# A change to a kernel

A Trainium2 kernel in raw Bass. Each change is traced through the code before it is run; then its result is given, and at the end why.

## The inputs

From the reference program:

~~~python
kernel_name = 'mk_seq_preln_d2_jaxref_r4_89e0f9'
~~~

The reference program's inputs, by name, type and shape:

~~~text
L0_attn_x: float32 [2, 4096, 512]
L0_attn_in_proj_w: float32 [512, 2048]
L0_attn_conv_w: float32 [1024, 1, 4]
L0_attn_conv_b: float32 [1024]
L0_attn_x_proj_w: float32 [1024, 160]
L0_attn_dt_proj_w: float32 [128, 1024]
L0_attn_dt_proj_b: float32 [1024]
L0_attn_out_proj_w: float32 [1024, 512]
L0_attn_A_log: float32 [1024, 16]
L0_attn_D_param: float32 [1024]
L0_ffn_factors: float32 [8, 512, 512]
L0_ffn_bias: float32 [512]
L1_attn_Wq: float32 [512, 512]
L1_attn_Wk: float32 [512, 512]
L1_attn_Wv: float32 [512, 512]
L1_attn_Wo: float32 [512, 512]
L1_attn_rms_w: float32 [512]
L1_ffn_ln_gamma: float32 [512]
L1_ffn_ln_beta: float32 [512]
L1_ffn_spline_bases: float32 [64, 8, 16]
L1_ffn_spline_slopes: float32 [64, 8, 16]
L1_ffn_output_scale: float32 [64]
~~~

## The kernel

This version passes the check below. Parts that the changes do not touch are left out, as marked.

~~~python
import numpy as np
import concourse.bass as bass
from concourse import mybir
from contextlib import ExitStack
F32 = mybir.dt.float32
F32R = mybir.dt.float32r
BF16 = mybir.dt.bfloat16
I32 = mybir.dt.int32
ALU = mybir.AluOpType
ACT = mybir.ActivationFunctionType
AX = mybir.AxisListType
P = 128
T = 512
# ... lines 14 to 17 left out
def wait(eng, sem, value):
    if not isinstance(value, int) or value > 0:
        eng.wait_ge(sem, value)
class Ring:
    def __init__(self, order, full, taken):
        self.order, self.full, self.taken = order, full, taken
        self.at = {use: q for q, (use, _) in enumerate(order)}
        self.per = {e: sum(1 for _, x in order if x == e) for e in taken}
    def bank(self, use):
        return self.at[use] % 2
    def filled(self, use, period):
# ... lines 29 to 37 left out
        sem, value = self.emptied(self.order[q + len(self.order)][0], period)
        return sem, value - self.per[self.order[q + len(self.order)][1]]
def mamba_block(nc, x, in_w, chan, xproj_w, dt_w, out_w, eye, tokmask, x1):
    BATCH, SEQ, HID = x.shape
    INTER = in_w.shape[1] // 2
    NSTATE = (xproj_w.shape[1] - dt_w.shape[0]) // 2
    RANK = dt_w.shape[0]
    KB = HID // P
    G = INTER // P
# ... lines 47 to 49 left out
    UP = 2 * NQ
    SP_ = RANK + 2 * NSTATE
# ... lines 52 to 54 left out
    TB = 4
# ... lines 56 to 59 left out
    with ctx:
        def sb(name, shape, dt=F32):
            return ctx.enter_context(nc.sbuf_tensor(name, shape, dt))
        def ps(name, shape):
            return ctx.enter_context(nc.psum_tensor(name, shape, F32))
        def sem(name):
            return ctx.enter_context(nc.semaphore(name))
        w_in = sb("w_in", [P, KB, 2 * INTER])
        w_xp = sb("w_xp", [P, G, SP_])
        w_dt = sb("w_dt", [P, INTER])
        w_out = sb("w_out", [P, G, HID])
        ch = sb("ch", [P, G, 7 + NSTATE])
        ident = sb("ident", [P, P])
        skip_w = sb("skip_w", [P, G, 64])
# ... lines 74 to 76 left out
        dts = sb("dts", [P, 2, T])
        xnT = sb("xnT", [P, KB, T])
        hid = [sb(f"hid{i}", [P, T + 3]) for i in range(2)]
        hist = sb("hist", [P, BATCH, G, 3])
        u = [sb(f"u{i}", [P, G, T]) for i in range(2)]
        gate = sb("gate", [P, G, T])
# ... lines 83 to 103 left out
        Y = [ps(f"Y{r}", [P, T]) for r in range(2)]
        PJ = [ps(f"PJ{i}", [P, T]) for i in range(2)]
# ... lines 106 to 110 left out
        conv_done, u_ready, gate_ready = sem("conv_done"), sem("u_ready"), sem("gate_ready")
# ... lines 112 to 114 left out
        bc_stored, sp_steps, pe_steps = sem("bc_stored"), sem("sp_steps"), sem("pe_steps")
# ... lines 116 to 119 left out
        z_ready, sum_done, y_ready = sem("z_ready"), sem("sum_done"), sem("y_ready")
        res_loaded = [sem(f"res_loaded{i}") for i in range(2)]
        x1_ready = sem("x1_ready")
        x1_stored = [sem(f"x1_stored{i}") for i in range(2)]
# ... lines 124 to 126 left out
        def uses(name, *which):
            return [((name, j), "dve" if name == "out" else "act") for j in which]
        two = (0, 1)
# ... lines 130 to 158 stand in the diff
        def periods(eng, body):
            for b in range(BATCH):
                body(0, b, b, b == 0, False)
# ... lines 162 to 167 left out
        def _(sp):
            def held(sem_, value):
                wait(sp, sem_, value)
                sp.sem_inc(sp_steps, 1)
            for cols, loaded in ((slice(0, INTER), w_hid_loaded), (slice(INTER, 2 * INTER), w_loaded)):
                for m in range(KB):
                    sp.dma_start(w_in[:, m, cols], in_w[m * P:(m + 1) * P, cols]).then_inc(loaded, 16)
            sp.dma_start(w_xp[:], xproj_w.rearrange("(g p) n -> p g n", p=P)).then_inc(w_loaded, 16)
# ... lines 176 to 196 left out
            def body(i, b, c, first, last):
                i_prev, b_prev, c_prev = (i, 0, c - 1) if b else (i - 1, 1, c - 1)
                i_next, b_next = (i + 1, 0) if b else (i, 1)
                for k in range(U):
# ... lines 201 to 218 left out
                    if not first:
# ... lines 220 to 227 left out
                        if k == 11:
                            store_x1(i_prev, b_prev, c_prev, 2)
                        if k == 12:
# ... lines 231 to 237 stand in the diff
            for j in range(NT):
                load_res(NI - 1, 1, NCH - 1, j)
                store_x1(NI - 1, 1, NCH - 1, j)
            for j in range(2):
                sp.wait_ge(x1_stored[j], 16 * 2 * NCH)
        @block.gpsimd
        def _(pool):
# ... lines 245 to 248 left out
            def ln_power(c_next, half):
                wait(pool, stats_ready, 2 * c_next + half + 1)
                nc.gpsimd.tensor_tensor(rstd[:], ve[:], minus_half[:, 0:2], ALU.pow).then_inc(rstd_ready, 1)
            def ssm_power(c_next):
                wait(pool, ssq_ready, c_next + 1)
                nc.gpsimd.tensor_tensor(rssm.rearrange("p j n -> p (j n)"), ssq.rearrange("p j n -> p (j n)"),
                                        minus_half[:], ALU.pow).then_inc(rssm_ready, 1)
            def spread_b(c_next, nq):
                pool.wait_ge(ssm_ready, c_next + 1)
# ... lines 258 to 292 left out
        def _(act):
            act.dma_start(xt[:], x_v[0, 0, :, 0:2, :]).then_inc(x_loaded, 16)
            act.dma_start(ch[:], chan).then_inc(small_loaded, 16)
            act.dma_start(ident[:], eye).then_inc(small_loaded, 16)
# ... lines 297 to 302 left out
            for r in range(2):
                rows = slice(64 * r, 64 * r + 64)
# ... lines 305 to 307 left out
            def take(ring_, use, period, out, part=P):
                act.wait_ge(ring_.full, ring_.filled(use, period))
                nc.scalar.copy(out, PJ[ring_.bank(use)][0:part, :]).then_inc(ring_.taken["act"], 1)
            def take_x(ring_, j, period):
                act.wait_ge(ring_.full, ring_.filled(("xT", j), period))
                nc.scalar.copy(xnT[:, :, j * P:(j + 1) * P],
                               PJ[ring_.bank(("xT", j))][:].rearrange("p (k t) -> p k t", k=KB)
                               ).then_inc(ring_.taken["act"], 1)
            def take_hid(ring_, m, period, c_next, slot):
# ... lines 317 to 323 stand in the diff
            def silu_u(c_next, slot, h):
                act.wait_ge(conv_done, c_next * G + (h + 1) * G // 2)
                part = u[slot][:, h * G // 2:(h + 1) * G // 2, :]
                nc.scalar.activation(part, part, ACT.Silu).then_inc(u_ready, 1)
            def square(ring_, n, period):
                act.wait_ge(ring_.full, ring_.filled(("xp", n), period))
                bank = PJ[ring_.bank(("xp", n))][:, 0:2 * SP_].rearrange("p (j n) -> p j n", j=2)
                nc.scalar.activation(ssm_sq[:, 2 * n:2 * n + 2, :], bank, ACT.Square).then_inc(sq_ready, 1)
                nc.scalar.copy(ssm[:, 2 * n:2 * n + 2, :], bank).then_inc(ring_.taken["act"], 1)
            def turned(ring_, period):
                act.wait_ge(ring_.full, ring_.filled(("turn", 0), period))
                nc.scalar.copy(by_block(dtnT[:]), PJ[ring_.bank(("turn", 0))][:].rearrange(
                    "p (b q) -> p b q", b=TB)).then_inc(ring_.taken["act"], 1)
                act.wait_ge(ring_.full, ring_.filled(("turn", 1), period))
                nc.scalar.copy(by_block(cT), PJ[ring_.bank(("turn", 1))][0:NSTATE, :].rearrange(
                    "p (b q) -> p b q", b=TB)).then_inc(ring_.taken["act"], 1)
            def dt_bias(ring_, p, period):
                for gi in range(2):
                    use = (f"dt{p}", gi)
                    act.wait_ge(ring_.full, ring_.filled(use, period))
                    nc.scalar.activation(dt[p % 2][:, gi, :], PJ[ring_.bank(use)][:], ACT.Identity,
                                         bias=ch[:, 2 * p + gi, 6:7]).then_inc(ring_.taken["act"], 1)
# ... lines 346 to 370 left out
            def body(i, b, c, first, last):
                nc.scalar.preload_act_table_set(EXP_LN_SET)
                def late(k):
                    if k in GATE_AT:
                        m = GATE_AT[k]
                        if m >= 6:
                            wait(act, y_ready, c * G)
                            take_gate(steady, m, c)
                        elif not last:
                            wait(act, y_ready, c * G + 2 * (m // 2) + 2)
                            take_gate(steady, m, c)
                        else:
                            act.drain().then_inc(steady.taken["act"], 1)
                    if k in HID_AT:
                        if last:
# ... lines 386 to 406 stand in the diff
                    if k == K_TURN and not last:
                        turned(steady, c)
                def long_piece(k):
                    if k in (5, 8):
                        half = slice(0, G // 2) if k == 5 else slice(G // 2, G)
                        nc.scalar.activation(gate[:, half, :], gate[:, half, :], ACT.Silu).then_inc(gate_ready, 1)
# ... lines 413 to 419 left out
                for k in range(U):
                    p, nq, gi = k // UP, k % UP // 2, k % 2
                    for n in range(4):
                        if k % UP == 0 and n == 0:
                            wait(act, dt_ready, PAIRS * c + p + 1)
# ... lines 425 to 432 stand in the diff
            periods(act, body)
        @block.vector
        def _(dve):
            def ln_stats(c_next, half):
                wait(dve, x_loaded, 16 * (2 * c_next + half + 1))
# ... lines 438 to 443 left out
                nc.vector.tensor_scalar(ve[:], mv[:, :, 1], 1.0, LN_EPS, ALU.mult, ALU.add).then_inc(stats_ready, 1)
            def ln_apply(c_next, half):
                wait(dve, rstd_ready, 2 * c_next + half + 1)
                for j in range(2):
                    last_ = nc.vector.tensor_scalar(xt[:, j, :], xt[:, j, :], mv[:, j, 0:1], rstd[:, j:j + 1],
# ... lines 449 to 455 stand in the diff
                dve.drain()
                dve.wait_ge(s_, v)
                nc.vector.tensor_copy(hist[:, b_next, m, :], h_[:, T:T + 3])
# ... lines 459 to 466 stand in the diff
                nc.vector.tensor_reduce(ssq[:, :, 0], ssm_sq[:, :, 0:RANK], AX.X, ALU.add)
                nc.vector.tensor_reduce(ssq[:, :, 1:3], ssm_sq[:, :, RANK:].rearrange("p j (q n) -> p j q n", q=2),
                                        AX.X, ALU.add)
                dve.drain()
                nc.vector.tensor_scalar(ssq[:, :, 0], ssq[:, :, 0], 1.0 / RANK, SSM_EPS, ALU.mult, ALU.add)
                nc.vector.tensor_scalar(ssq[:, :, 1:3], ssq[:, :, 1:3], 1.0 / NSTATE, SSM_EPS, ALU.mult, ALU.add)
                dve.drain().then_inc(ssq_ready, 1)
            def ssm_norm(ring_, period, c_next):
                wait(dve, rssm_ready, c_next + 1)
# ... lines 476 to 484 left out
            def dt_floor(ring_, p, period):
                s_, v = ring_.emptied((f"dt{p}", 1), period)
                dve.wait_ge(s_, v)
                nc.vector.tensor_scalar_min(dts[:], dt[p % 2][:], 30.0).then_inc(dt_min, 1)
            def dt_max(p, n):
                dve.wait_ge(dt_log, n + 1)
                nc.vector.tensor_tensor(dt[p % 2][:], dt[p % 2][:], dts[:], ALU.max).then_inc(dt_ready, 1)
# ... lines 492 to 498 stand in the diff
                wait(dve, res_loaded[j % 2], 16 * (c_prev * 2 + j // 2 + 1))
                nc.vector.tensor_tensor(res[:, j % 2, :], PJ[ring_.bank(("out", j))][:], res[:, j % 2, :], ALU.add
                                        ).then_inc(x1_ready, 1)
                dve.wait_ge(x1_ready, c_prev * NT + j + 1)
                dve.sem_inc(ring_.taken["dve"], 1)
            def y_out(p, c, slot):
                wait(dve, gate_ready, 2 * c + p // 2 + 1)
                dve.wait_ge(sum_done, c * U + UP * (p + 1))
                for r in range(2):
                    nc.vector.tensor_tensor(u[slot][:, 2 * p + r, :], Y[r][:], gate[:, 2 * p + r, :], ALU.mult
                                            ).then_inc(y_ready, 1)
# ... lines 510 to 567 left out
        def _(pe):
            def bank_of(ring_, use, period):
                sem_, value = ring_.before(use, period)
                wait(pe, sem_, value)
                return PJ[ring_.bank(use)]
            def turn_x(ring_, j, period, c_next):
                if j % 2 == 0:
                    wait(pe, xn_ready, 2 * c_next + j // 2 + 1)
                bank = bank_of(ring_, ("xT", j), period)
                for kb in range(KB):
                    last_ = nc.tensor.transpose(bank[:, kb * P:(kb + 1) * P], xt[:, j % 2, kb * P:(kb + 1) * P], ident[:])
                last_.then_inc(ring_.full, 1)
            def project(ring_, use, period, lo):
                bank = bank_of(ring_, use, period)
                for kb in range(KB):
# ... lines 583 to 596 stand in the diff
                for j in range(NT):
                    last_ = nc.tensor.transpose(bank[:, j * P:(j + 1) * P], ssm[:, j, 0:RANK], ident[:])
                last_.then_inc(ring_.full, 1)
                bank = bank_of(ring_, ("turn", 1), period)
                for j in range(NT):
                    last_ = nc.tensor.transpose(bank[0:NSTATE, j * P:(j + 1) * P], ssm[:, j, RANK + NSTATE:], ident[:])
                last_.then_inc(ring_.full, 1)
            def dt_proj(ring_, p, period):
                if p == 0:
                    pe.wait_ge(*ring_.emptied(("turn", 0), period))
                for gi in range(2):
                    bank = bank_of(ring_, (f"dt{p}", gi), period)
                    lo = (2 * p + gi) * P
                    nc.tensor.matmul(bank[:], w_dt[:, lo:lo + P], dtnT[:], start=True, stop=True).then_inc(ring_.full, 1)
            def turn_dtu(ring_, p, n, period):
                wait(pe, dtu_ready, n + 1)
# ... lines 613 to 619 stand in the diff
                    last_ = nc.tensor.matmul(bank[:], u[slot][:, g, j * P:(j + 1) * P], w_out[:, g, :],
                                             start=(g == 0), stop=(g == G - 1))
                return last_
            def b_product(k):
                nq, gi = k % UP // 2, k % 2
                for tb in range(TB):
                    for i in range(4):
                        rows = slice(32 * i, 32 * i + 32)
                        last_ = nc.tensor.matmul(BU[:, i * T:(i + 1) * T].rearrange("p (t b n) -> p b t n", b=TB, n=4)[:, tb], dtuT[rows, gi, tb, :],
                                                 spread[rows, nq, tb].rearrange("p t n -> p (t n)"),
                                                 start=True, stop=True, tile_position=(32 * i, 0))
                last_.then_inc(dbu_ready, 1)
            def skip_product(p, slot):
# ... lines 633 to 639 stand in the diff
                    for r in range(2):
                        rows = slice(64 * r, 64 * r + 64)
                        for gi in range(2):
                            last_ = nc.tensor.matmul(
                                Y[r][y_rows(r, gi), :], ident[rows, rows], s[(k_even + gi) % SLOTS][rows, n, :],
                                start=False, stop=(n == 3 and k_even % UP == UP - 2),
                                tile_position=(64 * r, y_rows(r, gi).start))
                last_.then_inc(sum_done, 1)
            pe.wait_ge(small_loaded, 48)
            for j in range(NT):
                turn_x(ahead, j, 0, 0)
            pe.wait_ge(ahead.taken["act"], NT)
            pe.wait_ge(w_hid_loaded, 16 * KB)
# ... lines 653 to 660 stand in the diff
                project(ahead, ("gate", m), 0, INTER + m * P)
            turn_dtu(ahead, 0, 0, 0)
            for m in (4, 5):
                project(ahead, ("gate", m), 0, INTER + m * P)
            pe.wait_ge(ahead.taken["act"], ahead.per["act"])
            pe.wait_ge(consts_ready, 2)
            def body(i, b, c, first, last):
                def sums(k):
# ... lines 669 to 672 left out
                    if k_even % UP == 0 and part == 0:
                        wait(pe, y_ready, c * G + 2 * (k_even // UP))
                        pe.sem_inc(pe_steps, 1)
                        skip_product(k_even // UP, b)
                    pe.wait_ge(z_ready, c * 2 * U + 2 * k - 1 if part == 0 else c * 2 * U + 2 * (k - 1))
                    pe.sem_inc(pe_steps, 1)
                    y_sum(k_even, part)
                def passed():
                    pe.drain().then_inc(steady.full, 1)
                def before(k):
# ... lines 683 to 692 stand in the diff
                def main(k):
                    if k in GATE_AT:
                        m = GATE_AT[k]
                        if m >= 6 or not last:
# ... lines 697 to 699 left out
                    if k in OUT_AT:
# ... lines 701 to 704 left out
                        else:
                            pe.wait_ge(y_ready, (c - 1) * G + G // 2 * (part + 1))
                            bank = PJ[steady.bank(("out", j))]
                            if part == 0:
                                bank_of(steady, ("out", j), c)
# ... lines 710 to 717 stand in the diff
                        else:
                            if k == 13:
# ... lines 720 to 726 stand in the diff
                        if p:
                            pe.wait_ge(*steady.emptied((f"tr{p}", 1), c))
                        elif not first:
                            pe.wait_ge(*steady.emptied(("tr0", 1), c - 1))
                    if k < UP and k % 2 == 0:
# ... lines 732 to 745 stand in the diff
                pe.wait_ge(z_ready, NCH * 2 * U - 1 + part)
                y_sum(U - 2, part)
            pe.wait_ge(y_ready, G * NCH)
            for j in range(NT):
                if j >= 2:
                    pe.wait_ge(after.taken["dve"], j - 1)
                for part in range(2):
                    last_ = out_proj(PJ[after.bank(("out", j))], j, part, 1)
                last_.then_inc(after.full, 1)
def blocks_after(nc, x1, w, out):
    BATCH, SEQ, HID = x1.shape
    KB = HID // P
    RANKS = w["factors"].shape[0]
    TILES = BATCH * SEQ // P
    HEADS, HD = 16, 32
    HG = HEADS * HD // P
# ... lines 762 to 765 left out
    RMS_EPS = 1e-5
# ... lines 767 to 770 left out
    with ctx:
        def sb(name, shape, dt=F32):
            return ctx.enter_context(nc.sbuf_tensor(name, shape, dt))
        def sem(name):
            return ctx.enter_context(nc.semaphore(name))
# ... lines 776 to 778 left out
        ident = sb("ident2", [P, P])
        ones = sb("ones", [P, P])
# ... lines 781 to 807 left out
        vv = [sb(f"vv{i}", [P, HID]) for i in range(2)]
        kd = [sb(f"kd{i}", [P, HID]) for i in range(2)]
        qTs = sb("qTs", [P, HG, P])
        qdT = sb("qdT", [P, HG, P])
        kTs = sb("kTs", [P, HG, P])
        scm = sb("scm", [P, 4, HG, P])
        w_part = [x2_all[:], scm[:].rearrange("p r g n -> p r (g n)")]
        w_sum = qk_all[:]
# ... lines 816 to 822 stand in the diff
        rrms = [sb(f"rrms{i}", [P, 1]) for i in range(2)]
        aTs = [sb(f"aTs{i}", [P, KB, P], F32R) for i in range(2)]
        x3 = [sb(f"x3_{i}", [P, HID]) for i in range(2)]
        x3n = [sb(f"x3n{i}", [P, HID]) for i in range(2)]
# ... lines 827 to 839 left out
        ohx = [sb(f"ohx{i}", [P, NTILE + DS]) for i in range(2)]
        ln = {n: (sb(f"st_{n}", [P, 6]), sb(f"mv_{n}", [P, 2]), sb(f"sd_{n}", [P, 1]), sb(f"rd_{n}", [P, 1]))
# ... lines 842 to 848 stand in the diff
        taken = {n: sem(f"taken_{n}") for n, _ in USES}
        def bank(name):
            return banks[AT[name] % 8]
        def num(t):
            return t[1] if t[0] is None else t[0] * 4 + t[1]
# ... lines 854 to 874 left out
        high_ready = {n: sem(f"high_ready_{n}") for n in ("xT", "x2T", "aT")}
        names = ("w_loaded2", "part_loaded0", "part_loaded1", "part_used", "setup_dve", "setup_act", "setup_pool", "setup_pe",
                 "xa_ready", "x1b_ready", "x2_ready", "xb_ready", "rot_parts", "qk_ready", "kd_ready", "qd_ready",
# ... lines 878 to 884 stand in the diff
        ohx_stored = [sem(f"ohx_stored{i}") for i in range(2)]
        var_ready = {n: sem(f"var_ready_{n}") for n in ln}
# ... lines 887 to 898 left out
        def _(sp):
            def held(sem_, value):
                wait(sp, sem_, value)
                sp.sem_inc(sp_steps, 1)
# ... lines 903 to 982 left out
        def _(act):
# ... lines 984 to 994 left out
            nc.scalar.copy(sign_b[:], banks[0][:]).then_inc(S["setup_act"], 1)
            def take(name, a, dst, view=lambda p: p[:]):
                act.wait_ge(filled[name], num(a) + 1)
                nc.scalar.copy(dst, view(bank(name))).then_inc(taken[name], 1)
            def take_high(name, a, parts):
                act.wait_ge(filled[name], num(a) + 1)
                nc.scalar.copy(parts[0][:].rearrange("p k n -> p (k n)"), bank(name)[:]).then_inc(high_ready[name], 1)
            def root(n, a, lag):
                wait(act, var_ready[n], num(a) + 1)
                nc.scalar.activation(ln[n][2][:], ln[n][1][:, 1:2], ACT.Sqrt, bias=LN_EPS).then_inc(sd_ready[n], 1)
            flat = "p (k n) -> p k n"
            def body(t):
                if valid(back(t, 1)):
                    a = back(t, 1)
                    wait(act, filled["ffn"], num(a))
                    take_high("xT", a, xaT)
                if valid(back(t, 2)):
                    a = back(t, 2)
                    wait(act, filled["v"], num(a))
                    take_high("x2T", a, xbT)
                if valid(back(t, 5)):
# ... lines 1016 to 1023 stand in the diff
                    act.wait_ge(filled["qT"], num(a) + 1)
                    nc.scalar.copy(qTs[:].rearrange("p k n -> p (k n)"), bank("qT")[:]).then_inc(qt_copied, 1)
                    take("kT", a, kTs[:].rearrange("p k n -> p (k n)"))
# ... lines 1027 to 1030 left out
                if valid(back(t, 2)):
                    a = back(t, 2)
                    s_ = a[1] % 2
                    wait(act, filled["kT"], num(a) - 1)
# ... lines 1035 to 1037 left out
                    wait(act, filled["at"], num(a) - 1)
# ... lines 1039 to 1041 left out
                if valid(back(t, 5)):
                    a = back(t, 5)
                    wait(act, S["xf_ready"], num(a) + 1)
                    wait(act, S["scored"], num(a) - 1)
# ... lines 1046 to 1060 stand in the diff
            dve.wait_ge(S["w_loaded2"], 16 * 16)
            dve.wait_ge(S["setup_pool"], 1)
            nc.vector.tensor_reduce(smean[:], tab[:, 1, :].rearrange("a (j g) -> a j g", g=GRID), AX.X, ALU.add
# ... lines 1064 to 1098 left out
            def norm(n, a, x_, dst, done):
# ... lines 1100 to 1102 left out
                nc.vector.tensor_scalar(dst, x_, ln[n][1][:, 0:1], ln[n][3][:], ALU.subtract, ALU.mult).then_inc(done, 1)
            def low(name, a, parts):
                dve.wait_ge(high_ready[name], num(a) + 1)
# ... lines 1106 to 1111 stand in the diff
                xs = ohx[s_][:, NTILE:NTILE + DS]
                dve.wait_ge(S["sg_ready"], num(a) + 1)
                nc.vector.tensor_tensor(pr[:], sg[s_][:], sign_b[:], ALU.mult)
# ... lines 1115 to 1151 left out
            def body(t):
                s5, s3, s2, s1, s4 = back(t, 5), back(t, 3), back(t, 2), back(t, 1), back(t, 4)
                if valid(s1):
                    low("xT", s1, xaT)
                if valid(s5):
                    stats("c", x3[s5[1] % 2][:])
# ... lines 1158 to 1164 stand in the diff
                    wait(dve, filled["at"], num(s3))
                    nc.vector.tensor_tensor(qdT[:].rearrange("p k n -> p (k n)"), bank("qT")[:],
                                            q_dec[:].rearrange("p k n -> p (k n)"), ALU.mult).then_inc(taken["qT"], 1)
# ... lines 1168 to 1178 left out
                if valid(t):
                    wait(dve, filled["xT"], num(t) - 1)
# ... lines 1181 to 1186 left out
                    nc.vector.scalar_tensor_tensor(x2[s1[1] % 4][:], bank("ffn")[:], float(RANKS) ** -0.5,
                                                   x1t[s1[1] % 2][:], ALU.mult, ALU.add)
# ... lines 1189 to 1223 left out
                    nc.vector.scalar_tensor_tensor(x3[s_][:], bank("wo")[:], rrms[s_][:], x2[s4[1] % 4][:],
                                                   ALU.mult, ALU.add).then_inc(taken["wo"], 1)
# ... lines 1226 to 1236 left out
        def _(pe):
# ... lines 1238 to 1242 left out
            def free(name, t):
                before = user_before(name, t)
                if before is not None:
                    pe.wait_ge(taken[before[0]], num(before[1]) + 1)
                return bank(name)
            def turn(name, t, src):
                b_ = free(name, t)
                for k in range(KB):
                    last_ = nc.tensor.transpose(b_[:, k * P:(k + 1) * P], src[:, k * P:(k + 1) * P], ident[:])
                last_.then_inc(filled[name], 1)
            def product(name, t, src, n):
                b_ = free(name, t)
# ... lines 1255 to 1259 left out
                last_.then_inc(filled[name], 1)
            def body(t):
                s1, s2, s3, s4 = back(t, 1), back(t, 2), back(t, 3), back(t, 4)
                if valid(s1):
                    pe.wait_ge(S["xa_ready"], num(s1) + 1)
                    turn("xT", t, xa[s1[1] % 2])
                if valid(s2):
# ... lines 1267 to 1274 stand in the diff
                    turn("kT", t, qk[s3[1] % 2][:, 1, :])
                if valid(s1):
                    pe.wait_ge(taken["xT"], num(s1) + 1)
                    product("ffn", t, xaT, "f")
                if valid(s2):
                    pe.wait_ge(taken["x2T"], num(s2) + 1)
                    for name in ("q", "k", "v"):
                        product(name, t, xbT, name)
                if valid(s3):
                    pe.wait_ge(qt_copied, num(s3) + 1)
                    pe.wait_ge(taken["kT"], num(s3) + 1)
                    for r in range(4):
                        free(f"sc{r}", t)
                    for g in range(HG):
                        for r in range(4):
                            rows = slice(HD * r, HD * r + HD)
                            last_ = nc.tensor.matmul(bank(f"sc{r}")[:, g * P:(g + 1) * P], kTs[rows, g, :],
                                                     qTs[rows, g, :], start=True, stop=True,
                                                     tile_position=(HD * r, 0))
# ... lines 1294 to 1300 stand in the diff
                    pe.wait_ge(S["kd_ready"], num(s3) + 1)
                    pe.wait_ge(taken["v"], num(s3) + 1)
                    b_ = free("kvu", t)
                    for g in range(HG):
                        cols = slice(g * P, (g + 1) * P)
                        last_ = nc.tensor.matmul(b_[:, cols], kd[s_][:, cols], vv[s_][:, cols],
                                                 start=(g == 0), stop=(g == HG - 1), skip_group_check=True)
                    last_.then_inc(filled["kvu"], 1)
                    pe.wait_ge(taken["qT"], num(s3) + 1)
                    if s3[0] is not None or s3[1] >= 2:
                        pe.wait_ge(S["kv_ready"], num(s3) - 1)
# ... lines 1312 to 1325 stand in the diff
        finish(nc, out_v, ohx_d, dict(
            R=w_part, od=decay[:].rearrange("p r g n -> p r (g n)"),
            eq=x1t[0][:].rearrange("p (t g) -> p t g", g=GRID), prod=qk_all, banks=banks,
            ident=ident, ones=ones, tab=tab, grid16=grid16, acc=acc,
# ... lines 1330 to 1334 left out
def finish(nc, out_v, ohx_d, buf, NTILE, DS, GRID, TILES):
    N = 4
    R, od, eq, prod, banks = buf["R"], buf["od"], buf["eq"], buf["prod"], buf["banks"]
    oq, ident, ones, tab, grid16 = buf["oq"], buf["ident"], buf["ones"], buf["tab"], buf["grid16"]
    acc, ext_T, ext_diag, ext = buf["acc"], buf["ext_T"], buf["ext_diag"], buf["ext"]
    ohTs, e, rdn, v16, gi, gf, gt, bsel, ssel = (buf[n] for n in (
# ... lines 1341 to 1343 left out
        def sem(name):
            return ctx.enter_context(nc.semaphore(name))
# ... lines 1346 to 1485 left out
def constants():
# ... lines 1487 to 1493 left out
    full = np.where(diff[None] >= 0, r[:, None, None] ** np.maximum(diff, 0)[None], 0.0)
# ... lines 1495 to 1513 left out
def kernel(**inputs):
# ... lines 1515 to 1544 left out
    x1 = nc.dram_tensor("x1", shape, F32, kind="Internal").ap()
# ... lines 1546 to 1551 left out
~~~

## The check

Each version is built for the chip and then run in the instruction-level simulator with its race detector on. The run must end, and the outputs must be finite and agree with the reference within bounds. A version can fail by a data race, a semaphore race, a deadlock, NaN or inf, wrong values, a read of memory that it has not written, or a refusal by the build. The simulator fills memory that was never written with NaN and refuses most reads of bytes that still belong to an earlier tile.

## Change 1, to the kernel above

~~~diff
--- before.py
+++ after.py
@@ -130,29 +130,31 @@
         ahead = ring(uses("xT", 0, 1, 2, 3) + uses("hid", *range(G)) + uses("xp", *two) + uses("turn", *two)
                      + uses("dt0", *two) + uses("gate", 0, 1, 2, 3) + uses("tr0", *two) + uses("gate", 4, 5), "ahead")
         steady = ring(uses("dt1", *two) + uses("out", 0) + uses("gate", 6, 7) + uses("out", 1) + uses("tr1", *two)
-                      + uses("xT", 0, 1) + uses("out", 2, 3) + uses("xT", 2, 3) + uses("dt2", *two)
-                      + uses("hid", 0, 1) + uses("tr2", *two) + uses("hid", 2) + uses("dt3", *two)
-                      + uses("hid", 3, 4, 5, 6, 7) + uses("gate", 0, 1) + uses("tr3", *two) + uses("xp", *two)
-                      + uses("gate", 2, 3) + uses("turn", *two) + uses("dt0", *two) + uses("gate", 4, 5)
-                      + uses("tr0", *two), "steady")
+                      + uses("xT", 0, 1) + uses("out", 2, 3) + uses("dt2", *two) + uses("xT", 2, 3)
+                      + uses("hid", 0, 1) + uses("tr2", *two) + uses("hid", 2, 3, 4, 5) + uses("dt3", *two)
+                      + uses("hid", 6, 7) + uses("gate", 0, 1) + uses("tr3", *two) + uses("xp", *two)
+                      + uses("gate", 2, 3) + uses("turn", *two) + uses("dt0", *two) + uses("gate", 4)
+                      + uses("tr0", *two) + uses("gate", 5), "steady")
         after = ring(uses("out", *range(NT)), "after")
-        GATE_AT = {3: 6, 4: 7, 21: 0, 22: 1, 25: 2, 26: 3, 29: 4, 30: 5}
+        GATE_AT = {3: 6, 4: 7, 21: 0, 22: 1, 26: 2, 27: 3, 30: 4, 31: 5}
         OUT_AT = {1: (0, 0), 2: (0, 1), 5: (1, 0), 6: (1, 1), 8: (2, 0), 9: (2, 1), 10: (3, 0), 11: (3, 1)}
         RES_AT = {3: 0, 6: 1, 10: 2, 11: 3}
         HID_AT = {13 + m: m for m in range(G)}
-        XT_AT = {8: (0, 1), 12: (2, 3)}
-        DT_AT = {0: 1, 12: 2, 16: 3, 28: 0}
-        MIN_AT = {0: 1, 13: 2, 16: 3, 28: 0}
-        LOG_AT = {1: 1, 13: 2, 18: 3, 28: 0}
-        MAX_AT = {3: 1, 14: 2, 22: 3, 30: 0}
-        DTU_AT = {4: 1, 14: 2, 22: 3, 30: 0}
+        XT_AT = {7: (0, 1), 12: (2, 3)}
+        DT_AT = {0: 1, 12: 2, 19: 3, 29: 0}
+        MIN_AT = {0: 1, 12: 2, 19: 3, 29: 0}
+        LOG_AT = {1: 1, 12: 2, 20: 3, 29: 0}
+        MAX_AT = {3: 1, 13: 2, 22: 3, 30: 0}
+        DTU_AT = {4: 1, 13: 2, 22: 3, 30: 0}
         TR_AT = {7: 1, 15: 2, 23: 3, 31: 0}
         Y_AT = {9: 0, 17: 1, 25: 2}
-        XP_AT = {23: 0, 24: 1}
-        K_TURN, K_SUMS, K_NORM = 27, 25, 26
+        XP_AT = {23: (0,), 24: (1, 2), 25: (3,)}
+        K_TURN, K_SUMS, K_NORM = 28, 26, 27
         def y_rows(r, gi):
             at = 64 * (gi if r == 0 else 1 - gi)
             return slice(at, at + 64)
+        def in_time(ap):
+            return ap.rearrange("p (b q) -> p q b", b=TB)
         def by_block(ap):
             return ap.rearrange("p (q b) -> p b q", b=TB)
         block = ctx.enter_context(nc.Block())
@@ -231,7 +233,7 @@
                             store_x1(i_prev, b_prev, c_prev, 3)
                     if k == 9 and not last:
                         load_x(steady, ("xT", 1), c, b_next, i_next, 1)
-                    if k == 28 and not last:
+                    if k == 29 and not last:
                         store_bc(steady, c, 1 - b)
             periods(sp, body)
             sp.wait_ge(bc_stored, 16 * NCH)
@@ -317,7 +319,8 @@
                 wait(act, conv_done, c_next * G + m - 1)
                 act.wait_ge(ring_.full, ring_.filled(("hid", m), period))
                 bank = PJ[ring_.bank(("hid", m))]
-                nc.scalar.activation(u[slot][:, m, :], bank[:], ACT.Identity, bias=ch[:, m, 4:5], scale=ch[:, m, 3:4])
+                nc.scalar.activation(in_time(u[slot][:, m, :]), bank[:].rearrange("p (q b) -> p q b", b=TB), ACT.Identity,
+                                     bias=ch[:, m, 4:5], scale=ch[:, m, 3:4])
                 nc.scalar.copy(hid[m % 2][:, 3:T + 3], bank[:]).then_inc(ring_.taken["act"], 1)
             def take_gate(ring_, m, period):
                 take(ring_, ("gate", m), period, gate[:, m, :])
@@ -386,21 +389,19 @@
                             act.drain().then_inc(steady.taken["act"], 1)
                         else:
                             take_hid(steady, HID_AT[k], c, c + 1, 1 - b)
-                    if k == 12:
-                        dt_bias(steady, 2, c)
-                    if k in XP_AT and not last:
-                        if k == 23:
-                            for q in range(2):
-                                wait(act, x1_stored[q], 32 * c)
-                        square(steady, XP_AT[k], c)
-                def early(k):
                     if k in XT_AT:
                         for j in XT_AT[k]:
                             if last:
                                 act.drain().then_inc(steady.taken["act"], 1)
                             else:
                                 take_x(steady, j, c)
-                    if k in (0, 16) or (k == 28 and not last):
+                    if k in (24, 25) and not last:
+                        if k == 24:
+                            for q in range(2):
+                                wait(act, x1_stored[q], 32 * c)
+                        square(steady, k - 24, c)
+                def early(k):
+                    if k in DT_AT and not (last and DT_AT[k] == 0):
                         dt_bias(steady, DT_AT[k], c)
                     if k in TR_AT and not (last and k == 31):
                         take_dtu(steady, TR_AT[k], c)
@@ -425,8 +426,11 @@
                         wait(act, scan_done, 4 * (c * U + k) + n - 1)
                         nc.scalar.activation(DA[n % 2][:], dt[p % 2][:, gi, :], ACT.Exp,
                                              scale=ch[:, 2 * p + gi, 7 + 4 * nq + n:8 + 4 * nq + n]).then_inc(da_ready, 1)
-                        if n == 1:
+                        if n == 1 and k > 0:
                             late(k - 1)
+                        if n == 1 and k == 0 and not first:
+                            wait(act, y_ready, (c - 1) * G + 6)
+                            take_gate(steady, 5, c - 1)
                         if n == 2:
                             early(k)
                     long_piece(k - 1)
@@ -449,7 +453,7 @@
                                                     ALU.subtract, ALU.mult)
                 last_.then_inc(xn_ready, 1)
             def conv(ring_, m, period, b_next, slot):
-                out = u[slot][:, m, :]
+                out = in_time(u[slot][:, m, :])
                 h_ = hid[m % 2]
                 nc.vector.tensor_copy(h_[:, 0:3], hist[:, b_next, m, :])
                 s_, v = ring_.emptied(("hid", m), period)
@@ -459,8 +463,8 @@
                 for tap in range(3):
                     if tap > 0:
                         dve.drain()
-                    last_ = nc.vector.scalar_tensor_tensor(out, h_[:, tap:tap + T], ch[:, m, tap:tap + 1], out,
-                                                           ALU.mult, ALU.add)
+                    last_ = nc.vector.scalar_tensor_tensor(out, h_[:, tap:tap + T].rearrange("p (q b) -> p q b", b=TB),
+                                                           ch[:, m, tap:tap + 1], out, ALU.mult, ALU.add)
                 last_.then_inc(conv_done, 1)
             def ssm_sums(c_next):
                 wait(dve, sq_ready, 2 * (c_next + 1))
@@ -492,7 +496,9 @@
             def dt_times_u(p, n, c_of, slot):
                 dve.wait_ge(u_ready, 2 * (c_of + 1))
                 dve.wait_ge(dt_ready, n + 1)
-                nc.vector.tensor_tensor(dts[:], dt[p % 2][:], u[slot][:, 2 * p:2 * p + 2, :], ALU.mult
+                nc.vector.tensor_tensor(dts[:].rearrange("p g (b q) -> p g b q", b=TB),
+                                        dt[p % 2][:].rearrange("p g (q b) -> p g b q", b=TB),
+                                        u[slot][:, 2 * p:2 * p + 2, :].rearrange("p g (b q) -> p g b q", b=TB), ALU.mult
                                         ).then_inc(dtu_ready, 1)
             def add_res(ring_, j, period, c_prev):
                 dve.wait_ge(ring_.full, ring_.filled(("out", j), period))
@@ -583,14 +589,17 @@
                     last_ = nc.tensor.matmul(bank[:], w_in[:, kb, lo:lo + P], xnT[:, kb, :],
                                              start=(kb == 0), stop=(kb == KB - 1))
                 last_.then_inc(ring_.full, 1)
-            def x_proj(ring_, n, period, c_next, slot):
-                wait(pe, u_ready, 2 * (c_next + 1))
-                bank = bank_of(ring_, ("xp", n), period)
-                for j in range(2):
-                    for g in range(G):
-                        last_ = nc.tensor.matmul(bank[:, j * SP_:(j + 1) * SP_], by_block(u[slot][:, g, :])[:, 2 * n + j],
-                                                 w_xp[:, g, :], start=(g == 0), stop=(g == G - 1))
-                last_.then_inc(ring_.full, 1)
+            def x_proj(ring_, tb, period, c_next, slot):
+                use = ("xp", tb // 2)
+                if tb % 2 == 0:
+                    wait(pe, u_ready, 2 * (c_next + 1))
+                    bank_of(ring_, use, period)
+                bank = PJ[ring_.bank(use)]
+                for g in range(G):
+                    last_ = nc.tensor.matmul(bank[:, tb % 2 * SP_:(tb % 2 + 1) * SP_], u[slot][:, g, tb * P:(tb + 1) * P],
+                                             w_xp[:, g, :], start=(g == 0), stop=(g == G - 1))
+                if tb % 2 == 1:
+                    last_.then_inc(ring_.full, 1)
             def turn_ssm(ring_, period, c_next):
                 wait(pe, ssm_ready, c_next + 1)
                 bank = bank_of(ring_, ("turn", 0), period)
@@ -613,7 +622,7 @@
                 for gi in range(2):
                     bank = bank_of(ring_, (f"tr{p}", gi), period)
                     for tb in range(TB):
-                        last_ = nc.tensor.transpose(bank[:, tb * P:(tb + 1) * P], by_block(dts[:, gi, :])[:, tb], ident[:])
+                        last_ = nc.tensor.transpose(bank[:, tb * P:(tb + 1) * P], dts[:, gi, tb * P:(tb + 1) * P], ident[:])
                     last_.then_inc(ring_.full, 1)
             def out_proj(bank, j, part, slot):
                 for g in range(G // 2 * part, G // 2 * part + G // 2):
@@ -633,7 +642,8 @@
                 for r in range(2):
                     rows = slice(64 * r, 64 * r + 64)
                     for gi in range(2):
-                        nc.tensor.matmul(Y[r][y_rows(r, gi), :], skip_w[rows, 2 * p + gi, :], u[slot][rows, 2 * p + gi, :],
+                        nc.tensor.matmul(by_block(Y[r][y_rows(r, gi), :]), skip_w[rows, 2 * p + gi, :],
+                                         u[slot][rows, 2 * p + gi, :].rearrange("p (b q) -> p b q", b=TB),
                                          start=True, stop=False, tile_position=(64 * r, y_rows(r, gi).start))
             def y_sum(k_even, part):
                 for n in range(2 * part, 2 * part + 2):
@@ -653,8 +663,8 @@
             for m in range(G):
                 project(ahead, ("hid", m), 0, m * P)
             pe.wait_ge(w_loaded, 16 * (KB + 3))
-            for n in range(2):
-                x_proj(ahead, n, 0, 0, 0)
+            for tb in range(TB):
+                x_proj(ahead, tb, 0, 0, 0)
             turn_ssm(ahead, 0, 0)
             dt_proj(ahead, 0, 0)
             for m in range(4):
@@ -683,10 +693,7 @@
                     if k in TR_AT and not (last and k == 31):
                         p = TR_AT[k]
                         turn_dtu(steady, p, PAIRS * c + (p if p else PAIRS), c)
-                    if k in XT_AT:
-                        for j in XT_AT[k]:
-                            passed() if last else turn_x(steady, j, c, c + 1)
-                    if k in (0, 16) or (k == 28 and not last):
+                    if k in DT_AT and not (last and DT_AT[k] == 0):
                         dt_proj(steady, DT_AT[k], c)
                     if k == K_TURN and not last:
                         turn_ssm(steady, c, c + 1)
@@ -710,8 +717,12 @@
                             last_ = out_proj(bank, j, part, 1 - b)
                             if part == 1:
                                 last_.then_inc(steady.full, 1)
-                    if k == 12:
-                        dt_proj(steady, 2, c)
+                    if k in XT_AT:
+                        for j in XT_AT[k]:
+                            if last:
+                                passed()
+                            else:
+                                turn_x(steady, j, c, c + 1)
                     if k in HID_AT:
                         if last:
                             passed()
@@ -720,7 +731,8 @@
                                 pe.wait_ge(*steady.emptied(("xT", 3), c))
                             project(steady, ("hid", HID_AT[k]), c, HID_AT[k] * P)
                     if k in XP_AT and not last:
-                        x_proj(steady, XP_AT[k], c, c + 1, 1 - b)
+                        for tb in XP_AT[k]:
+                            x_proj(steady, tb, c, c + 1, 1 - b)
                 for k in range(U):
                     if k % UP == 0:
                         p = k // UP
@@ -732,14 +744,14 @@
                         wait(pe, spread_ready, NQ * c + k // 2 + 1)
                     wait(pe, scan_done, 4 * (c * U + k))
                     b_product(k)
-                    sums_first = k == 12 or (k % 2 == 1 and k != 11)
-                    if k % 2 == 1 and sums_first:
+                    sums_first = k % 2 == 1 and k != 11
+                    if sums_first:
                         sums(k)
                     before(k)
-                    if k % 2 == 0 and sums_first:
+                    if k == 12:
                         sums(k)
                     main(k)
-                    if not sums_first:
+                    if not sums_first and k != 12:
                         sums(k)
             periods(pe, body)
             for part in range(2):
@@ -816,7 +828,6 @@
         kv = [sb(f"kv{i}", [P, HG, P]) for i in range(BATCH)]
         kvd = sb("kvd", [P, HG, P])
         kvu = sb("kvu", [P, HG, P])
-        at_s = [sb(f"at_s{i}", [P, HID]) for i in range(2)]
         junk = sb("junk", [P, HID])
         sdiag = junk[0:NTILE, :].rearrange("a (i j) -> a i j", j=DS)
         rsum = [sb(f"rsum{i}", [P, 1]) for i in range(2)]
@@ -842,7 +853,7 @@
               for n in ("a", "b", "c", "d")}
         banks = [ctx.enter_context(nc.psum_tensor(f"bank{i}", [P, HID], F32)) for i in range(8)]
         ohx_d = nc.dram_tensor("ohx_d", (TILES, P, NTILE + DS), F32, kind="Internal").ap()
-        USES = [("xT", 1), ("x2T", 2), ("aT", 4), ("qT", 3), ("kT", 3), ("ffn", 1), ("q", 2), ("k", 2), ("v", 2),
+        USES = [("xT", 1), ("x2T", 2), ("ss", 4), ("qT", 3), ("kT", 3), ("ffn", 1), ("q", 2), ("k", 2), ("v", 2),
                 ("sc0", 3), ("sc1", 3), ("sc2", 3), ("sc3", 3), ("wo", 4), ("kvu", 3), ("at", 3)]
         AT = {n: p for p, (n, _) in enumerate(USES)}
         filled = {n: sem(f"filled_{n}") for n, _ in USES}
@@ -878,7 +889,7 @@
                  "kvd_ready", "kvu_ready", "kv_ready", "rms_ready", "x3_ready", "x3n_ready", "r_ready",
                  "xf_normed", "xf_scaled", "xf_ready", "sg_ready", "ohx_ready", "scored")
         S = {n: sem(n) for n in names}
-        sp_steps, qt_copied = sem("sp_steps2"), sem("qt_copied")
+        sp_steps, qt_copied, pe_steps = sem("sp_steps2"), sem("qt_copied"), sem("pe_steps2")
         x1_loaded = [sem(f"x1_loaded{i}") for i in range(2)]
         rot_loaded = [sem(f"rot_loaded{i}") for i in range(2)]
         r_stored = [sem(f"r_stored{i}") for i in range(2)]
@@ -1016,8 +1027,12 @@
                     root("c", back(t, 5), 5)
                 if valid(back(t, 4)):
                     a = back(t, 4)
-                    wait(act, filled["wo"], num(a))
-                    take_high("aT", a, aTs)
+                    s_ = a[1] % 2
+                    act.wait_ge(filled["ss"], num(a) + 1)
+                    wait(act, S["x3_ready"], num(a) - 1)
+                    nc.scalar.activation(rsum[s_][:], bank("ss")[:, 0:1], ACT.Sqrt, bias=RMS_EPS, scale=1.0 / HID
+                                         ).then_inc(S["rms_ready"], 1)
+                    act.drain().then_inc(taken["ss"], 1)
                 if valid(back(t, 3)):
                     a = back(t, 3)
                     wait(act, filled["sc3"], num(a))
@@ -1046,15 +1061,12 @@
                     nc.scalar.activation(sg[a[1] % 2][:], xf[a[1] % 2][:], ACT.Sign).then_inc(S["sg_ready"], 1)
                 if valid(back(t, 3)):
                     a = back(t, 3)
-                    s_ = a[1] % 2
-                    act.drain()
+                    wait(act, filled["ss"], num(a))
                     act.wait_ge(filled["at"], num(a) + 1)
-                    wait(act, S["x3_ready"], num(a) - 1)
-                    nc.scalar.activation(junk[:], bank("at")[:], ACT.Square, accum_out=rsum[s_][:])
-                    nc.scalar.copy(at_s[s_][:], bank("at")[:])
-                    act.drain().then_inc(taken["at"], 1)
-                    nc.scalar.activation(rsum[s_][:], rsum[s_][:], ACT.Sqrt, bias=RMS_EPS, scale=1.0 / HID
-                                         ).then_inc(S["rms_ready"], 1)
+                    nc.scalar.activation(junk[:], bank("at")[:], ACT.Square)
+                    wait(act, filled["wo"], num(a))
+                    nc.scalar.copy(aTs[0][:].rearrange("p k n -> p (k n)"), bank("at")[:])
+                    act.drain().then_inc(high_ready["aT"], 1)
             steps(act, body)
         @block.vector
         def _(dve):
@@ -1106,6 +1118,11 @@
                 nc.vector.tensor_tensor(parts[1][:].rearrange("p k n -> p (k n)"), bank(name)[:],
                                         parts[0][:].rearrange("p k n -> p (k n)"), ALU.subtract
                                         ).then_inc(taken[name], 1)
+            def low_at(a):
+                dve.wait_ge(high_ready["aT"], num(a) + 1)
+                nc.vector.tensor_tensor(aTs[1][:].rearrange("p k n -> p (k n)"), bank("at")[:],
+                                        aTs[0][:].rearrange("p k n -> p (k n)"), ALU.subtract
+                                        ).then_inc(taken["at"], 1)
             def score(a):
                 s_ = a[1] % 2
                 oh = ohx[s_][:, 0:NTILE]
@@ -1158,7 +1175,7 @@
                 if valid(s2):
                     low("x2T", s2, xbT)
                 if valid(s4):
-                    low("aT", s4, aTs)
+                    low_at(s4)
                 if valid(s3):
                     dve.wait_ge(filled["qT"], num(s3) + 1)
                     dve.wait_ge(qt_copied, num(s3) + 1)
@@ -1267,8 +1284,12 @@
                     pe.wait_ge(S["xb_ready"], num(s2) + 1)
                     turn("x2T", t, xb[s2[1] % 2])
                 if valid(s4):
-                    pe.wait_ge(taken["at"], num(s4) + 1)
-                    turn("aT", t, at_s[s4[1] % 2])
+                    pe.wait_ge(high_ready["aT"], num(s4) + 1)
+                    b_ = free("ss", t)
+                    for k in range(KB):
+                        last_ = nc.tensor.matmul(b_[:, 0:1], junk[:, k * P:(k + 1) * P], ones[:, 0:1],
+                                                 start=(k == 0), stop=(k == KB - 1))
+                    last_.then_inc(filled["ss"], 1)
                 if valid(s3):
                     pe.wait_ge(S["qk_ready"], num(s3) + 1)
                     turn("qT", t, qk[s3[1] % 2][:, 0, :])
@@ -1294,7 +1315,7 @@
                             if g == HG - 1:
                                 last_.then_inc(filled[f"sc{r}"], 1)
                 if valid(s4):
-                    pe.wait_ge(taken["aT"], num(s4) + 1)
+                    pe.wait_ge(taken["at"], num(s4) + 1)
                     product("wo", t, aTs, "o")
                 if valid(s3):
                     s_ = s3[1] % 2
@@ -1312,14 +1333,17 @@
                     b_ = free("at", t)
                     for g in range(HG):
                         cols = slice(g * P, (g + 1) * P)
-                        nc.tensor.matmul(b_[:, cols], qdT[:, g, :], kv[s_][:, g, :], start=(g == 0), stop=False,
+                        nc.tensor.matmul(b_[:, cols], kv[s_][:, g, :], qdT[:, g, :], start=(g == 0), stop=False,
                                          skip_group_check=True)
                     for r in range(4):
                         pe.wait_ge(taken[f"sc{r}"], num(s3) + 1)
-                        for g in range(HG):
-                            cols = slice((4 * g + r) * HD, (4 * g + r + 1) * HD)
-                            last_ = nc.tensor.matmul(b_[:, cols], scm[:, r, g, :], vv[s_][:, cols], start=False,
-                                                     stop=(r == 3 and g == HG - 1), skip_group_check=True)
+                    pe.sem_inc(pe_steps, 1)
+                    for g in range(HG):
+                        for r in range(4):
+                            head = slice((4 * g + r) * HD, (4 * g + r + 1) * HD)
+                            last_ = nc.tensor.matmul(b_[HD * r:HD * (r + 1), g * P:(g + 1) * P], vv[s_][:, head],
+                                                     scm[:, r, g, :], start=False, stop=(r == 3 and g == HG - 1),
+                                                     tile_position=(0, HD * r), skip_group_check=True)
                     last_.then_inc(filled["at"], 1)
             steps(pe, body)
         region.close()
~~~

### Trace

1. Hunks in order.
- Ring order and tables: `steady` is reordered, the `*_AT` tables move, and `in_time` is new.
- SP: `store_bc` moves to k 29.
- `take_hid`, `conv`: `u` is written through `in_time`.
- ACT: xT moves to `late`, squares to 24 and 25, every dt bias to `early`, and gate 5 to the next period's k=0.
- `dt_times_u`, `x_proj`, `turn_dtu`, `skip_product`: block-ordered `u` and `dts`.
- PE body: xT goes to `main`, dt2 to `before`, and xp is split by tb.
- Second block: `at_s` and the aT turn are removed. `at` is produced transposed, `ss` takes the old aT place (bank 2), sums of squares come from PE, and `pe_steps2` is new.

2. Layout of `u`. Time is t = 4q + b. `in_time` views stored (b q) as (q b), and both `take_hid` and `conv` pair it with bank or `h_` viewed as (q b), so element (q,b) lands at b*128+q. SiLU is elementwise. `x_proj` reads `tb*P:(tb+1)*P`, which is times 4q+tb, the set that `by_block(...)[:, 2*n+j]` gave.

3. Does `dts` mix orders? `dt_floor` and `dt_max` use it in time order with `dt`. Then `dt_times_u` overwrites it in (b q), with `dt` read as (q b) -> b q and `u` as (b q). The transposes read contiguous blocks, matching the new order.

4. Y. `skip_product` writes `by_block(Y)` from `u` as b q, so Y stays in time order and all 512 columns are covered. The start flag clears only each output's own 64-row quadrants. `y_sum` adds in time order. `y_out` multiplies Y by `gate`, both in time order, and stores `u` in time order, which is what `out_proj` slices. By then skip, dt and x_proj have used that pair, because Y waits on `sum_done`. Orders agree.

5. Ring positions: dt1 0-1, out0 2, gate6,7 3-4, out1 5, tr1 6-7, xT0,1 8-9, out2,3 10-11, dt2 12-13, xT2,3 14-15, hid0,1 16-17, tr2 18-19, hid2-5 20-23, dt3 24-25, hid6,7 26-27, gate0,1 28-29, tr3 30-31, xp 32-33, gate2,3 34-35, turn 36-37, dt0 38-39, gate4 40, tr0 41-42, gate5 43. There are 44, so parity holds across periods.

6. PE order against it. k=7: before tr1, main xT0,1. k=8..11: out2, out3. k=12: before dt2, main xT2,3. k=13,14: hid0,1. k=15: tr2, hid2. k=16..18: hid3-5. k=19: dt3, hid6. k=20: hid7. 21,22: gates 0,1. k=23: tr3, tb0. k=24: tb1 (fills xp0), tb2. k=25: tb3. 26,27: gates 2,3. 28 turn, 29 dt0, 30 gate4, 31 tr0 then gate5. This equals the list.

7. ACT order. `late(k)` runs in iteration k+1 at n=1, before `early(k+1)`. Late 18 (hid5) precedes early 19 (dt3); late 22 (gate1) precedes early 23 (tr3); late 24 and 25 take xp0 and xp1; early 28 (turn) precedes early 29 (dt0); late 30 (gate4) precedes early 31 (tr0). Gate5 comes at the next k=0, n=1, before early 0 (dt1). It matches the list.

8. Does gate5 deadlock the next period? dt1,0 waits for position 42 (tr0,1), taken at iteration 31. dt1,1 waits for gate5, taken at n=1. That take needs PE `main(31)`, already issued ahead of k=0, and `y_ready` at (c-1)*8+6, given at DVE k 25. `early(0)` follows at n=2. In period 0 the first wait is 39-40, at or below zero, and the guard `not first` skips the take. SiLU on the upper half comes at `long_piece(8)`, after it. In the last period nobody later needs the missing take. No cycle.

9. Timing of dt. Could DVE wait on something ACT reaches only later? The distance MIN=DT held at 16 and 28 and now holds at 12, 19, 29. LOG 12 with MAX 13, and LOG 29 with MAX 30, copy the distance of the old LOG 13, MAX 14, while LOG 20 and MAX 22 leave more. The `dt` buffers: bias 2 at k 12 overwrites dt[0], last used at k 7; bias 3 at 19 overwrites dt[1], last used at 15; bias 0 at 29, last used at 23. `dts` is refilled only after the previous tr, since ACT takes tr before the next dt.

10. xT at PE `main(7)` sits before `b_product(8)`, where formerly it followed it. It needs `xn_ready` at 2*(c+1)+1. The DVE body that places `ln_apply` for half 0 is left out; were it inside iteration 8 there would be a cycle. The printed lines do not show that. The bank waits themselves close: positions 6 and 7 are taken by early 7.

11. SSM chain. xp1 squares at iteration 26, K_SUMS 26, K_NORM 27, turn at 28, dt0 at 29: each distance is the old one plus one. `turn_ssm` now precedes `sums(28)`, but it waits only for DVE work of iteration 27 and gate3's take at ACT iteration 28, n=1, which needs scans through 27. The pool schedule is left out. The two xp groups in one bank are sequential, so the second start clears only bits of a finished group.

12. Transposed attention. `matmul(b_[:, cols], kv, qdT)` gives v-feature by token. The second product, `vv[:, head]` (128x32) against `scm` (128x128), gives 32x128 on partitions 32r, with position (0, 32r), which the Trainium skill's tensor engine page requires for column tiles. Start at g=0 clears the bank; g 1..3 overwrite, then the tiles add. Feature 128g+32r+d sits at partition 32r+d of block g, as `wo` expects.

13. Sum of squares. `junk` is feature by token; PE contracts partitions with `ones[:, 0:1]`, giving [128,1] over KB chunks. ACT takes sqrt(ss/HID + eps). `junk` overwrite waits for `filled["ss"]` at num(a), so the previous read has ended. `rsum` reuse waits for x3 of a-2. fp32 operands are legal.

14. Are `aTs` and bank 7 guarded? ACT writes `aTs[0]` after `filled["wo"]` num(a). DVE writes `aTs[1]` after `high_ready["aT"]`, put on a drain, hence after the same wait. `wo` waits for `taken["at"]`. Bank 7's next user is `k` of the next step, whose `free` waits for `taken["at"]` from `low_at`; DVE reaches it after xT, stats c and x2T, of which xT and x2T are fed by PE turns issued before `k`. Bank 2: `sc1` waits for `taken["ss"]`, given on a drain after the sqrt.

15. Does ACT stall at `filled["ss"]`? PE issues ss after the xT and x2T turns, needing `high_ready["aT"]` from ACT's previous step. It comes through. The wait for all four `sc` takes before the tiles needs only mask copies of this step, not `at`. The DVE wait for `rms_ready` is left out; its printed consumer is in s4, where the root now arrives.

16. Removed waits: the ACT `drain` ahead of Square loses its purpose, as `rsum` is no longer accumulated there and `junk` is guarded. SBUF shrinks by two tiles.

17. Weighing: no fault follows from printed lines. The riskiest new access is the deferred read of bank 7 by `low_at`, closed by `.then_inc(taken["at"], 1)` and `free`. The remaining doubt is unseen scheduling around PE `main(7)`, where a deadlock would arise. The forecast is a pass.

Verdict before the run: it passes the check (chance of passing: 77 in 100).

### Result

The version passed the check. It also gave the right result on a Trainium2 chip.

## Why change 1 passed

A near version deadlocked:

~~~text
DeadlockException: Deadlock detected!
simulate(): machine quiescent with 51 timeline(s) still parked — deadlock:
  core 0 I-10645: parked on SemWait { wait: SyncWait { sync_type: semaphore, id: 127, ant_name: Some("scan_done"), wait_mode: sem_ge_imm, wait_value: Some(136), wait_reg: None }, receive_overhead_ns: 29 }
  core 0 I-132: parked on SemWait { wait: SyncWait { sync_type: semaphore, id: 124, ant_name: Some("spread_ready"), wait_mode: sem_ge_imm, wait_value: Some(8), wait_reg: None }, receive_overhead_ns: 0 }
[cut]
~~~

From that version to this one:

~~~diff
--- before.py
+++ after.py
@@ -427,6 +427,9 @@
                         nc.scalar.activation(DA[n % 2][:], dt[p % 2][:, gi, :], ACT.Exp,
                                              scale=ch[:, 2 * p + gi, 7 + 4 * nq + n:8 + 4 * nq + n]).then_inc(da_ready, 1)
-                        if n == 1:
+                        if n == 1 and k > 0:
                             late(k - 1)
+                        if n == 1 and k == 0 and not first:
+                            wait(act, y_ready, (c - 1) * G + 6)
+                            take_gate(steady, 5, c - 1)
                         if n == 2:
                             early(k)
~~~

The fragile place is the end of a period. `GATE_AT` puts gate 5 at 31, but ACT calls `late(k - 1)` during iteration k, so `late(31)` never occurs. The added `take_gate(steady, 5, c - 1)` at k == 0, n == 1 supplies the fortieth ACT take of the 44-use ring, before `early(0)` takes dt1. Its wait, `(c - 1) * G + 6`, is the one `late` would apply to m = 5.

In the near version `late(-1)` does nothing, so `taken["act"]` ends period 0 one short. In period 1 the dt1,0 take stands in for gate 5 on PE. DVE's `dt_floor`, at `MIN_AT` 0, then needs one more ACT take after both dt1 takes. The next is gate 6, at ACT iteration 4, which needs scans that the blocked DVE does not issue. PE's own wait before gate 6 needs the same missing count.

The message fits. `scan_done` 136 is 4*(32+2), period 1, k = 2: likely PE before `b_product(2)`, though ACT's n = 1 wait there has the same value. The `spread_ready` 8 waiter cannot be named from the printed lines. The deciding rule comes from the code: every ACT use in the ring needs exactly one increment per period, except where nothing follows. The message confirms only the stall.

The trace in hindsight. Steps 7 and 8 decided it: ACT order matches the ring, and gate 5 is taken "at the next k=0, n=1, before early 0 (dt1)". Step 8's 39-40 also recounts: 44 uses less 4 `out` uses give 40 ACT takes. One clause of step 11 is false: it says each distance is the old one plus one, but the second square, `K_SUMS`, `K_NORM`, `K_TURN` and dt0 all moved by one iteration (25, 25, 26, 27, 28 to 26, 26, 27, 28, 29), so the distances between them did not change. The verdict does not depend on it. Step 8 did not spell out that without this take DVE's `dt_floor` would stall too. Step 10 left open the unseen `ln_apply` schedule; step 11 lacked the Pool schedule and step 15 the DVE wait for `rms_ready`. The simulator pass settles those for the deadlock question, and the chip run gave the right result.

To carry over. When a ring use moves to the last slot of a period and its consumer runs one iteration behind, check that the consumer's loop still reaches it, and count the releases per period against every engine's wait on that semaphore.
